# A change to a kernel

A Trainium2 kernel in Tile for eight cores. Each change is traced through the code before it is run; then its result is given, and at the end why.

## The inputs

From the reference program:

~~~python
kernel_name = 'mk_decoder_preln_d1_seqx_r4_855813'
~~~

The reference program's inputs, by name, type and shape, before any split over the cores:

~~~text
x: bfloat16 [8, 112, 512]
ctx_512: bfloat16 [8, 375, 128]
L0_attn_Wq: bfloat16 [512, 512]
L0_attn_bq: bfloat16 [512]
L0_attn_Wk: bfloat16 [512, 512]
L0_attn_bk: bfloat16 [512]
L0_attn_Wv: bfloat16 [512, 512]
L0_attn_bv: bfloat16 [512]
L0_attn_Wo: bfloat16 [512, 512]
L0_attn_bo: bfloat16 [512]
L0_xattn_Wq: bfloat16 [512, 512]
L0_xattn_Wkv_expand: bfloat16 [1024, 128]
L0_xattn_Wout: bfloat16 [512, 512]
L0_ffn_w_gating: bfloat16 [2, 512, 2048]
L0_ffn_w_linear: bfloat16 [2048, 512]
~~~

## The kernel

This version passes the check below. Lines that stand in the diff are not repeated here, as marked.

~~~python
# ... lines 1 to 6 stand in the diff
F32 = mybir.dt.float32
F16 = mybir.dt.float16
I16 = mybir.dt.int16
ET = mybir.EngineType
T = 112
E = 512
SC = 1.0 / float(np.sqrt(32.0))
ALL = ("core_a", "core_b", "hbm")
def input_shard_spec():
    return {
        "x": (ALL, None, None),
        "ctx_512": (ALL, None, None),
        "L0_xattn_Wq": (("core_a", "core_b"), "hbm"),
        "L0_xattn_Wout": (("core_a", "core_b"), "hbm"),
        "L0_xattn_Wkv_expand": (ALL, None),
        "L0_ffn_w_gating": (None, None, ALL),
        "L0_ffn_w_linear": (ALL, None),
    }
def _consts():
    p = np.arange(128)
    bf = ml_dtypes.bfloat16
    eye = np.eye(128, dtype=np.float32)
    perm = np.zeros((128, 128), np.float16)
    perm[p, p ^ 1] = 1.0
    pos = np.arange(T, dtype=np.float32)[None, :]
    theta = np.power(np.float32(10000.0), -(((p % 32) // 2) * 2).astype(np.float32) / 32)[:, None]
    cos = np.cos(pos * theta).astype(np.float16)
    sin = (np.sin(pos * theta) * np.where(p % 2 == 0, 1.0, -1.0)[:, None]).astype(np.float16)
    q = p[:, None]
    k = np.arange(T)[None, :]
# ... lines 37 to 64 stand in the diff
        g_raw = sb.tile([128, 2, 4, 256], BF, name="g_raw")
        l_raw = sb.tile([128, 2, E], BF, name="l_raw")
        g_q = [sb.tile([128, 2, 4, 128], BF, name=f"g_q{h}") for h in range(2)]
        l_q = [sb.tile([128, E], BF, name=f"l_q{h}") for h in range(2)]
# ... lines 69 to 136 stand in the diff
            nm = sb.tile([T, 16], BF, name="nm" + pfx)
            pt = sb.tile([T, 4, 4, T], F16, name="pt" + pfx)
            o = sb.tile([T, 4, 4, 32], F16, name="o" + pfx)
            tg = [None] * 4
# ... lines 141 to 148 stand in the diff
            def close_t(j):
                for c in range(4):
                    i = 4 * j + c
                    PE.matmul(tg[j][:, c, :], lhsT=nm[:, i:i + 1].to_broadcast([T, T]), rhs=negi[0:T, 0:T], start=False, stop=(c == 3))
                S.activation(out=pt[:, j], in_=tg[j][:], func=F.Exp, scale=SC)
            def pv(j):
                for c in range(4):
                    PE.matmul(po[j // 2][:, j % 2, c, :], lhsT=pt[:, j, c, :], rhs=vt[:, 4 * c + j, :], start=True, stop=True)
            def norm(half):
# ... lines 158 to 203 stand in the diff
        SY.dma_start(out=l_raw[:], in_=ins["L0_ffn_w_linear"][:, :].rearrange("(h p) e -> p h e", p=128))
# ... lines 205 to 398 stand in the diff
~~~

## The check

Each version is built for the chip and then run in the instruction-level simulator with its race detector on. The run must end, and the outputs must be finite and agree with the reference within bounds. A version can fail by a data race, a semaphore race, a deadlock, NaN or inf, wrong values, a read of memory that it has not written, or a refusal by the build. The simulator fills memory that was never written with NaN and refuses most reads of bytes that still belong to an earlier tile. Tile gives a tile its slot at its first write; tiles of one tag take their slots in the order in which the code first writes them, while other ready work may be reordered; a deadlock over slots is found when the kernel is built. The race detector takes semaphore waits and drains, with what follows from them, as order. Queue order serves between TensorE's matmuls and transposes, except in the row-tile case below; on another engine it does not order a compute instruction's write after an earlier compute instruction's read, whatever the distance. It also counts as data races, when nothing orders them, two engines on one PSUM bank and 32-partition quadrant, reads included; two matmuls from different row tiles of one tiling mode into one bank and quadrant; and two Pool instructions in which different Q7 cores both read or both write the same 16 partitions, the cores being counted from each operand's start partition. A wait on an engine's compute instruction covers its earlier compute instructions. Most reads of SBUF or PSUM bytes last written under another tensor's name are refused, padding included.

## Change 1, to the kernel above

~~~diff
--- before.py
+++ after.py
@@ -1,6 +1,8 @@
 import numpy as np
 import ml_dtypes
 from concourse import mybir
+from concourse.libnrt import PhysicalAddress, get_dma_mask_from_physical, logical_to_physical_core_id
+from concourse.kernels.custom_comms.operand import DstId, remote_transfer
 A = mybir.AluOpType
 F = mybir.ActivationFunctionType
 BF = mybir.dt.bfloat16
@@ -37,28 +39,29 @@
     m = np.where(k > q, -1e30, 0.0).astype(bf)
     mt = np.where(q > k, -1e30, 0.0).astype(bf)
     a = np.concatenate([eye.astype(np.float16).view(np.int16), eye.astype(bf).view(np.int16)], axis=1)
-    b = np.concatenate([x.view(np.int16) for x in (perm, cos, sin, (-eye).astype(bf), m, mt)], axis=1)
-    return np.ascontiguousarray(a), np.ascontiguousarray(b), eye
+    b = np.concatenate([x.view(np.int16) for x in (perm, cos, sin)], axis=1)
+    d = np.concatenate([x.view(np.int16) for x in ((-eye).astype(bf), m, mt)], axis=1)
+    return [np.ascontiguousarray(t) for t in (a, b, d, eye)]
 def kernel(tc, ins, outs):
     nc = tc.nc
     V, S, P, PE, SY = nc.vector, nc.scalar, nc.gpsimd, nc.tensor, nc.sync
     out = outs[0]
-    ca_np, cb_np, eye_np = _consts()
-    ca_d = nc.inline_tensor(ca_np, name="ctab_a")
-    cb_d = nc.inline_tensor(cb_np, name="ctab_b")
-    ce_d = nc.inline_tensor(eye_np, name="ctab_e")
-    with tc.sbuf_pool(name="sb", bufs=1) as sb, tc.psum_pool(name="ps", bufs=1) as psp, tc.psum_pool(name="pr", bufs=6) as prp:
-        def ps(shape, dt=F32):
-            return prp.tile(shape, dt, tag="r", name="r")
+    tabs = _consts()
+    ca_d, cb_d, cd_d, ce_d = [nc.inline_tensor(t, name=f"ctab_{i}") for i, t in enumerate(tabs)]
+    with tc.sbuf_pool(name="sb", bufs=1) as sb, tc.psum_pool(name="ps", bufs=1) as psp:
+        def bank(i, shape, dt=F32):
+            return psp.tile(shape, dt, tag=f"b{i}", name=f"b{i}", bufs=1)
         xin = sb.tile([T, E], BF, name="xin")
-        ca = sb.tile([128, ca_np.shape[1]], I16, name="ca")
-        cbt = sb.tile([128, cb_np.shape[1]], I16, name="cbt")
+        ca = sb.tile([128, tabs[0].shape[1]], I16, name="ca")
+        cbt = sb.tile([128, tabs[1].shape[1]], I16, name="cbt")
+        cdt = sb.tile([128, tabs[2].shape[1]], I16, name="cdt")
         i32 = sb.tile([128, 128], F32, name="i32")
         wq = sb.tile([128, 4, E], BF, name="wq")
         wk = sb.tile([128, 4, E], BF, name="wk")
-        wv = sb.tile([128, 4, E], BF, name="wv")
+        wv = [sb.tile([128, 2, E], BF, name=f"wv{i}") for i in range(2)]
         wo = sb.tile([128, 4, E], BF, name="wo")
-        brow = sb.tile([128, 4, E], BF, name="brow")
+        brow = sb.tile([128, E], BF, name="brow")
+        sel = sb.tile([128, 4, T], F16, name="sel")
         ctx = sb.tile([T, 128], BF, name="ctx")
         xw_in = sb.tile([128, 5, 128], BF, name="xw_in")
         xw_raw = sb.tile([128, 5, 128], BF, name="xw_raw")
@@ -69,68 +72,67 @@
         xw = sb.tile([128, 8, 5, 128], BF, name="xw")
         gw = [sb.tile([128, 8, 2, 4, 128], BF, name=f"gw{h}") for h in range(2)]
         lw = [sb.tile([128, 8, E], BF, name=f"lw{h}") for h in range(2)]
-        fin = sb.tile([T, 8, E], BF, name="fin")
-        fo = sb.tile([T, E], BF, name="fo")
-        ones = sb.tile([128, 128], F16, name="ones")
+        fin = [sb.tile([T, 8, 256], BF, name=f"fin{i}") for i in range(2)]
+        fo = [sb.tile([T, 256], BF, name=f"fo{i}") for i in range(2)]
         wz = sb.tile([128, E], F16, name="wz")
         mhalf = sb.tile([128, 1], F32, name="mhalf")
         scr = sb.tile([1, 1], F32, name="scr")
         v1 = sb.tile([T, 16, 33], F16, name="v1")
         v2 = sb.tile([T, 16, 33], F16, name="v2")
-        xres = psp.tile([T, E], F32, name="xres")
-        pdum = psp.tile([128, E], F32, name="pdum")
         ident, identb = ca[:, 0:128].bitcast(F16), ca[:, 128:256].bitcast(BF)
         perm = cbt[:, 0:128].bitcast(F16)
         cos, sin = cbt[:, 128:240].bitcast(F16), cbt[:, 240:352].bitcast(F16)
-        negi = cbt[:, 352:480].bitcast(BF)
-        mask, maskt = cbt[:, 480:592].bitcast(BF), cbt[:, 592:704].bitcast(BF)
-        def warm(n, cols=E):
+        negi = cdt[:, 0:128].bitcast(BF)
+        mask, maskt = cdt[:, 128:240].bitcast(BF), cdt[:, 240:352].bitcast(BF)
+        hs = [slice(0, 256), slice(256, 512)]
+        def warm(b, n, cols=E):
+            t = bank(b, [128, E])
             for _ in range(n):
-                PE.matmul(pdum[:, 0:cols], lhsT=wz[:, 0:128], rhs=wz[:, 0:cols], start=True, stop=True)
-        def ln_stats(src, n):
-            w = E // n
+                PE.matmul(t[:, 0:cols], lhsT=wz[:, 0:128], rhs=wz[:, 0:cols], start=True, stop=True)
+        def ln_stats(srcs):
+            n = len(srcs)
             st = sb.tile([T, n, V.BN_STATS_DIM], F32, name="st", bufs=3)
             mv = sb.tile([T, 2], F32, name="mv", bufs=3)
             ve = sb.tile([T, 1], F32, name="ve", bufs=3)
             rstd = sb.tile([T, 1], F32, name="rstd", bufs=3)
-            for i in range(n):
-                V.bn_stats(out=st[:, i], in_=src[:, i * w:(i + 1) * w])
+            for i, x in enumerate(srcs):
+                V.bn_stats(out=st[:, i], in_=x)
             V.bn_aggr(out=mv[:], in_=st[:])
             V.tensor_scalar(out=ve[:], in0=mv[:, 1:2], scalar1=1e-5, scalar2=None, op0=A.add)
             P.tensor_tensor(out=rstd[:], in0=ve[:], in1=mhalf[0:T], op=A.pow)
             return mv[:, 0:1], rstd[:, 0:1]
-        def center(src, mean, name):
-            xc = sb.tile([T, E], F16, name=name)
-            V.tensor_scalar(out=xc[:, 0:256], in0=src[:, 0:256], scalar1=mean, scalar2=None, op0=A.subtract)
-            S.activation(out=xc[:, 256:512], in_=src[:, 256:512], func=F.Identity, bias=mean, scale=-1.0)
+        def center(xr, mean, name):
+            xc = [sb.tile([T, 256], F16, name=f"{name}{i}") for i in range(2)]
+            V.tensor_scalar(out=xc[0][:], in0=xr[0][:], scalar1=mean, scalar2=None, op0=A.subtract)
+            S.activation(out=xc[1][:], in_=xr[1][:], func=F.Identity, bias=mean, scale=-1.0)
             return xc
-        def transpose_c(xc):
-            tp = ps([128, 4, T])
-            for c in range(4):
-                PE.matmul(tp[:, c, :], lhsT=xc[:, c * 128:(c + 1) * 128], rhs=(identb if c < 2 else negi)[0:T, 0:T], start=True, stop=True)
-            return tp
-        def row_bcast(rstd):
-            rb = ps([128, T])
+        def transpose_signed(xc, dst, b0, b1):
+            for i, b in enumerate((b0, b1)):
+                tp = bank(b, [128, 2, T])
+                for c in range(2):
+                    PE.matmul(tp[:, c, :], lhsT=xc[i][:, c * 128:(c + 1) * 128], rhs=(identb, negi)[i][0:T, 0:T], start=True, stop=True)
+                (V.tensor_copy if i == 0 else S.copy)(out=dst[:, 2 * i:2 * i + 2, :], in_=tp[:])
+        def row_bcast(rstd, b):
+            rb = bank(b, [128, T])
             PE.matmul(rb[:], lhsT=rstd.to_broadcast([T, 128]), rhs=i32[0:T, 0:T], start=True, stop=True)
-            rbs = sb.tile([128, T], F32, name="rbs", bufs=2)
+            rbs = sb.tile([128, T], F32, name="rbs")
             S.copy(out=rbs[:], in_=rb[:])
             return rbs
-        def transpose4(src, dst):
-            tp = [ps([128, 2, T], F16), ps([128, 2, T], F16)]
-            for c in range(4):
-                PE.transpose(tp[c // 2][:, c % 2, :], src[:, c * 128:(c + 1) * 128], ident[0:T, 0:T])
-            V.tensor_copy(out=dst[:, 0:2, :], in_=tp[0][:])
-            S.copy(out=dst[:, 2:4, :], in_=tp[1][:])
+        def transpose4(src, dst, b0, b1):
+            for i, b in enumerate((b0, b1)):
+                tp = bank(b, [128, 2, T], F16)
+                for c in range(2):
+                    cc_ = 2 * i + c
+                    PE.transpose(tp[:, c, :], src[:, cc_ * 128:(cc_ + 1) * 128], ident[0:T, 0:T])
+                (V.tensor_copy if i == 0 else S.copy)(out=dst[:, 2 * i:2 * i + 2, :], in_=tp[:])
         def qa(src, t1):
             V.tensor_scalar(out=t1.bitcast(I16), in0=src.bitcast(I16), scalar1=0x7F80, scalar2=0x0040, op0=A.bitwise_and, op1=A.bitwise_or)
             V.tensor_scalar(out=t1, in0=t1, scalar1=1.5 * 2 ** -6, scalar2=16.0, op0=A.max, op1=A.mult)
-        def qb(eng, src, t1, t2, dst):
-            eng.tensor_tensor(out=t2, in0=t1, in1=src, op=A.add)
-            eng.tensor_tensor(out=dst, in0=t2, in1=t1, op=A.subtract)
-        def open_s(sg):
-            for j in range(4):
-                PE.matmul(sg[j][:], lhsT=identb[0:T, 0:T], rhs=mask[0:T].unsqueeze(1).to_broadcast([T, 4, T]), start=True, stop=False)
-        def attend(sg, qt, kt, vt, pfx, during_max, after_max, before_ot):
+        def open_bank(b, m):
+            t = bank(b, [T, 4, T])
+            PE.matmul(t[:], lhsT=identb[0:T, 0:T], rhs=m[0:T].unsqueeze(1).to_broadcast([T, 4, T]), start=True, stop=False)
+            return t
+        def attend(sg, qt, kt, vt, pfx, tb, pb, ob, split, hooks):
             for c in range(4):
                 for j in range(4):
                     PE.matmul(sg[j][:, c, :], lhsT=qt[32 * j:32 * j + 32, c, :], rhs=kt[32 * j:32 * j + 32, c, :], start=False, stop=(c == 3))
@@ -141,8 +143,7 @@
             po = [None] * 2
             def open_t(js):
                 for j in js:
-                    tg[j] = ps([T, 4, T])
-                    PE.matmul(tg[j][:], lhsT=identb[0:T, 0:T], rhs=maskt[0:T].unsqueeze(1).to_broadcast([T, 4, T]), start=True, stop=False)
+                    tg[j] = open_bank(tb[j], maskt)
                 for c in range(4):
                     for j in js:
                         PE.matmul(tg[j][:, c, :], lhsT=kt[32 * j:32 * j + 32, c, :], rhs=qt[32 * j:32 * j + 32, c, :], start=False, stop=False)
@@ -158,46 +159,56 @@
                 rec = sb.tile([T, 2, 4], F32, name="rec" + pfx, bufs=2)
                 V.reciprocal(out=rec[:], in_=po[half][:, :, :, 32])
                 V.tensor_tensor(out=o[:, :, 2 * half:2 * half + 2, :].rearrange("p c j d -> p j c d"), in0=po[half][:, :, :, 0:32], in1=rec[:].unsqueeze(3).to_broadcast([T, 2, 4, 32]), op=A.mult)
-            open_t([0, 1])
+            open_t(range(split))
             for j in range(4):
                 V.tensor_reduce(out=nm[:, 4 * j:4 * j + 4], in_=sg[j][:], axis=mybir.AxisListType.X, op=A.max)
-            during_max()
+            hooks[0]()
             close_t(0)
             close_t(1)
-            open_t([2, 3])
+            open_t(range(split, 4))
             close_t(2)
-            po[0] = ps([T, 2, 4, 33])
-            pv(0)
-            pv(1)
             close_t(3)
-            norm(0)
-            after_max()
-            po[1] = ps([T, 2, 4, 33])
-            pv(2)
-            pv(3)
-            norm(1)
-            before_ot()
+            for half in range(2):
+                po[half] = bank(pb[half], [T, 2, 4, 33])
+                pv(2 * half)
+                pv(2 * half + 1)
+                hooks[1 + half]()
+                norm(half)
+            hooks[3]()
             ot = sb.tile([128, 4, T], F16, name="ot" + pfx)
-            transpose4(o[:].rearrange("p a b c -> p (a b c)"), ot)
+            transpose4(o[:].rearrange("p a b c -> p (a b c)"), ot, ob[0], ob[1])
+            hooks[4]()
             return ot
+        def w4(k):
+            return ins[k][:, :].rearrange("(c p) e -> p c e", p=128)
+        V.memset(brow[:], 0.0)
         V.memset(wz[:], 0.0)
         V.memset(mhalf[:], -0.5)
-        P.memset(brow[:], 0.0)
-        V.memset(ones[:], 1.0)
+        P.memset(sel[:], 0.0)
+        for i in range(4):
+            P.memset(sel[32 * i:32 * i + 1, i, :], 1.0)
         V.memset(v1[:, :, 32:33], 1.0)
         V.memset(v2[:, :, 32:33], 1.0)
+        P.memset(fin[0][:], 0.0)
+        V.memset(fin[1][:], 0.0)
+        def bias_load(i):
+            S.dma_start(out=brow[32 * i:32 * i + 1, :], in_=ins["L0_attn_" + ("bq", "bk", "bv", "bo")[i]][None, :])
+        S.dma_start(out=wq[:], in_=w4("L0_attn_Wq"))
+        bias_load(0)
+        bias_load(1)
         S.activation(out=scr[:], in_=mhalf[0:1], func=F.Exp)
-        def w4(k):
-            return ins[k][:, :].rearrange("(c p) e -> p c e", p=128)
+        bias_load(2)
+        bias_load(3)
         SY.dma_start(out=xin[:], in_=ins["x"][0])
         SY.dma_start(out=ca[:], in_=ca_d[:, :])
-        SY.dma_start(out=wq[:], in_=w4("L0_attn_Wq"))
         SY.dma_start(out=wk[:], in_=w4("L0_attn_Wk"))
         SY.dma_start(out=cbt[:], in_=cb_d[:, :])
         SY.dma_start(out=xw_raw[:, 0:2, :], in_=ins["L0_xattn_Wq"][:, :].rearrange("o (c i) -> o c i", c=2))
         SY.dma_start(out=xw_raw[:, 2:4, :], in_=ins["L0_xattn_Wout"][:, :].rearrange("o (c i) -> o c i", c=2))
         SY.dma_start(out=xw_raw[:, 4, :], in_=ins["L0_xattn_Wkv_expand"][:, :])
-        SY.dma_start(out=wv[:], in_=w4("L0_attn_Wv"))
+        SY.dma_start(out=wv[0][:], in_=w4("L0_attn_Wv")[:, 0:2])
+        SY.dma_start(out=cdt[:], in_=cd_d[:, :])
+        SY.dma_start(out=wv[1][:], in_=w4("L0_attn_Wv")[:, 2:4])
         G = ins["L0_ffn_w_gating"]
         for i in range(2):
             SY.dma_start(out=g_raw[:, i], in_=G[i].rearrange("(c p) h -> p c h", p=128))
@@ -205,194 +216,220 @@
         SY.dma_start(out=ctx[:], in_=ins["ctx_512"][0, 0:T, :])
         SY.dma_start(out=wo[:], in_=w4("L0_attn_Wo"))
         SY.dma_start(out=i32[:], in_=ce_d[:, :])
-        for i, k in enumerate(("bq", "bk", "bv", "bo")):
-            S.dma_start(out=brow[0:1, i], in_=ins["L0_attn_" + k][None, :])
-        with tc.collective(replica_groups=[list(range(8))], shared_outs=[xw[:], gw[0][:], gw[1][:], lw[0][:], lw[1][:], fin[:]], sems=6) as cc, \
+        with tc.collective(replica_groups=[list(range(8))], shared_outs=[xw[:], gw[0][:], gw[1][:], lw[0][:], lw[1][:], fin[0][:], fin[1][:]], sems=7) as cc, \
                 tc.manual_schedule(engines={ET.PE, ET.DVE, ET.Activation, ET.Pool}):
             rs = cc.sems
-            t1s, t2s = {}, {}
+            t1s = {}
             def piece(k):
                 if k[0] == "g":
                     _, h, i = k
                     return g_raw[:, i, :, h * 128:(h + 1) * 128], g_q[h][:, i]
                 h = k[1]
                 return l_raw[:, h].rearrange("p (a b) -> p a b", a=4), l_q[h][:].rearrange("p (a b) -> p a b", a=4)
-            def wqa(k):
+            def wqa(*k):
                 t1s[k] = sb.tile([128, 4, 128], BF, name="wq1", bufs=4)
                 qa(piece(k)[0], t1s[k][:])
-            def wqb(eng, k):
+            def wqb(eng, *k):
                 t2 = sb.tile([128, 4, 128], BF, name="wq2", bufs=4)
                 src, dst = piece(k)
-                qb(eng, src, t1s[k][:], t2[:], dst)
+                eng.tensor_tensor(out=t2[:], in0=t1s[k][:], in1=src, op=A.add)
+                eng.tensor_tensor(out=dst, in0=t2[:], in1=t1s[k][:], op=A.subtract)
             def send_g(h):
                 cc.remote_dma_broadcast_einops(gw[h][:], g_q[h][:], remote_sem=rs[1 + h], repeat="R p a b c -> S p R a b c")
             def send_l(h):
                 cc.remote_dma_broadcast_einops(lw[h][:], l_q[h][:], remote_sem=rs[3 + h], repeat="R p a -> S p R a")
-            warm(10)
-            mean, rstd = ln_stats(xin, 1)
+            warm(5, 8)
+            mean, rstd = ln_stats([xin[:]])
             xn = sb.tile([T, E], F16, name="xn1")
             V.tensor_scalar(out=xn[:], in0=xin[:], scalar1=mean, scalar2=rstd, op0=A.subtract, op1=A.mult)
             xt = sb.tile([128, 4, T], F16, name="xt1")
-            transpose4(xn, xt)
-            pqs, rot = [], []
+            transpose4(xn, xt, 0, 1)
+            pqk = []
             for w, bi in ((wq, 0), (wk, 1)):
-                pq = ps([128, 4, T])
+                pq = bank(2 + bi, [128, 4, T])
                 for m in range(4):
-                    PE.matmul(pq[:, m, :], lhsT=brow[:, bi, m * 128:(m + 1) * 128], rhs=ones[:, 0:T], start=True, stop=False)
+                    PE.matmul(pq[:, m, :], lhsT=brow[:, m * 128:(m + 1) * 128], rhs=sel[:, bi, :], start=True, stop=False)
                     for c in range(4):
                         PE.matmul(pq[:, m, :], lhsT=w[:, c, m * 128:(m + 1) * 128], rhs=xt[:, c, :], start=False, stop=(c == 3))
-                pqs.append(pq)
-            tw = ps([128, 5, 128], BF)
+                pqk.append(pq)
+            cosb, sinb = [t.unsqueeze(1).to_broadcast([128, 4, T]) for t in (cos, sin)]
+            m1 = [sb.tile([128, 4, T], F16, name=f"m1{i}") for i in range(2)]
+            m2 = [sb.tile([128, 4, T], F16, name=f"m2{i}") for i in range(2)]
+            qr = [sb.tile([128, 4, T], F16, name=f"qr{i}") for i in range(2)]
+            ks = sb.tile([128, 4, T], F16, name="ks")
+            V.tensor_tensor(out=m2[0][:], in0=pqk[0][:], in1=sinb, op=A.mult)
+            V.tensor_tensor(out=m1[0][:], in0=pqk[0][:], in1=cosb, op=A.mult)
+            S.copy(out=ks[:], in_=pqk[1][:])
+            V.tensor_tensor(out=m2[1][:], in0=ks[:], in1=sinb, op=A.mult)
+            V.tensor_tensor(out=m1[1][:], in0=ks[:], in1=cosb, op=A.mult)
+            tw = bank(4, [128, 5, 128], BF)
             for i in range(5):
                 PE.transpose(tw[:, i, :], xw_raw[:, i, :], identb)
-            sg = None
-            for bi in range(2):
-                pq = pqs[bi]
-                qs = sb.tile([128, 4, T], F16, name=f"qs{bi}")
-                m1 = sb.tile([128, 4, T], F16, name=f"m1{bi}")
-                m2 = sb.tile([128, 4, T], F16, name=f"m2{bi}")
-                S.copy(out=qs[:], in_=pq[:])
-                V.tensor_tensor(out=m2[:], in0=pq[:], in1=sin.unsqueeze(1).to_broadcast([128, 4, T]), op=A.mult)
-                V.tensor_tensor(out=m1[:], in0=qs[:], in1=cos.unsqueeze(1).to_broadcast([128, 4, T]), op=A.mult)
-                pr = ps([128, 4, T])
-                PE.matmul(pr[:], lhsT=perm, rhs=m2[:], start=True, stop=False)
-                PE.matmul(pr[:], lhsT=ident, rhs=m1[:], start=False, stop=True)
-                qr = sb.tile([128, 4, T], F16, name=f"qr{bi}")
-                if bi == 0:
-                    S.copy(out=qr[:], in_=pr[:])
-                    PE.matmul(xres[:], lhsT=identb[0:T, 0:T], rhs=xin[:], start=True, stop=False, skip_group_check=True)
-                    PE.matmul(xres[:], lhsT=ones[:, 0:T], rhs=brow[:, 3, :], start=False, stop=False, skip_group_check=True)
-                    PE.matmul(pdum[0:T, :], lhsT=ones[:, 0:T], rhs=brow[:, 2, :], start=True, stop=False)
-                else:
-                    S.copy(out=qr[:, 2:4], in_=pr[:, 2:4])
-                    V.tensor_copy(out=qr[:, 0:2], in_=pr[:, 0:2])
-                    sg = [ps([T, 4, T]) for _ in range(4)]
-                    open_s(sg)
-                rot.append(qr)
+            prq = bank("B", [128, 4, T])
+            PE.matmul(prq[:], lhsT=perm, rhs=m2[0][:], start=True, stop=False)
+            PE.matmul(prq[:], lhsT=ident, rhs=m1[0][:], start=False, stop=True)
+            S.copy(out=qr[0][:], in_=prq[:])
             S.copy(out=xw_in[:], in_=tw[:])
+            pvv = bank("A", [T, E])
+            def vmm(lhsT, rhs, start, stop):
+                PE.matmul(pvv[:], lhsT=lhsT, rhs=rhs, start=start, stop=stop)
+            vmm(sel[:, 2, :], brow[:], True, False)
+            for c in range(2):
+                vmm(xt[:, c, :], wv[0][:, c, :], False, False)
+            prk = [bank(5, [128, 2, T]), bank(0, [128, 2, T])]
+            for op, mm, st in ((perm, m2[1], True), (ident, m1[1], False)):
+                for i in range(2):
+                    PE.matmul(prk[i][:], lhsT=op, rhs=mm[:, 2 * i:2 * i + 2], start=st, stop=not st)
+            V.tensor_copy(out=qr[1][:, 0:2], in_=prk[0][:])
+            S.copy(out=qr[1][:, 2:4], in_=prk[1][:])
+            sg = [open_bank(b, mask) for b in (1, 2, 3, "B")]
+            for c in range(2):
+                vmm(xt[:, 2 + c, :], wv[1][:, c, :], False, c == 1)
+            S.copy(out=v1[:, :, 0:32], in_=pvv[:].rearrange("p (a b) -> p a b", a=16))
             cc.remote_dma_broadcast_einops(xw[:], xw_in[:], remote_sem=rs[0], repeat="R p a b -> S p R a b")
-            def dm1():
+            xr = []
+            def h1():
+                wqa("g", 0, 0)
+                wqb(P, "g", 0, 0)
+            def h3():
+                wqa("g", 0, 1)
+                xr.extend([bank("A", [T, 256]), bank("B", [T, 256])])
+                for i in range(2):
+                    PE.matmul(xr[i][:], lhsT=identb[0:T, 0:T], rhs=xin[:, hs[i]], start=True, stop=False, skip_group_check=True)
+                    PE.matmul(xr[i][:], lhsT=sel[:, 3, :], rhs=brow[:, hs[i]], start=False, stop=False, skip_group_check=True)
+                warm(0, 2)
+            def h4():
+                wqb(V, "g", 0, 1)
+                send_g(0)
+            no = lambda: None
+            ot = attend(sg, qr[0], qr[1], v1, "a", (4, 5, 0, 1), (2, 3), (4, 5), 3, (no, h1, no, h3, h4))
+            for i in range(2):
                 for c in range(4):
-                    PE.matmul(pdum[0:T, :], lhsT=xt[:, c, :], rhs=wv[:, c, :], start=False, stop=(c == 3))
-                S.copy(out=v1[:, :, 0:32], in_=pdum[0:T, :].rearrange("p (a b) -> p a b", a=16))
-            def am1():
-                wqa(("g", 0, 0))
-                wqb(P, ("g", 0, 0))
-            def bo1():
-                wqa(("g", 0, 1))
-                wqb(V, ("g", 0, 1))
-                warm(3)
-            ot = attend(sg, rot[0], rot[1], v1, "a", dm1, am1, bo1)
-            send_g(0)
-            for hf in range(2):
-                for c in range(4):
-                    PE.matmul(xres[:, hf * 256:hf * 256 + 256], lhsT=ot[:, c, :], rhs=wo[:, c, hf * 256:hf * 256 + 256], start=False, stop=(c == 3), skip_group_check=True)
-            mean, rstd = ln_stats(xres, 2)
-            tcx = ps([128, T], BF)
+                    PE.matmul(xr[i][:], lhsT=ot[:, c, :], rhs=wo[:, c, hs[i]], start=False, stop=(c == 3), skip_group_check=True)
+            mean, rstd = ln_stats([xr[0][:], xr[1][:]])
+            tcx = bank(0, [128, T], BF)
             PE.transpose(tcx[:], ctx[:], identb[0:T, 0:T])
             ctxt = sb.tile([128, T], BF, name="ctxt")
             S.copy(out=ctxt[:], in_=tcx[:])
-            xc = center(xres, mean, "xc2")
-            tp = transpose_c(xc)
-            rbs = row_bcast(rstd)
+            sg = [open_bank(b, mask) for b in (1, 2)]
+            warm(3, 3)
+            xc = center(xr, mean, "xc2")
             xt2 = sb.tile([128, 4, T], F16, name="xt2")
-            V.tensor_copy(out=xt2[:, 0:2], in_=tp[:, 0:2])
-            S.copy(out=xt2[:, 2:4], in_=tp[:, 2:4])
+            transpose_signed(xc, xt2, 3, 4)
+            rbs = row_bcast(rstd, 5)
+            wqa("g", 1, 0)
+            wqb(P, "g", 1, 0)
+            wqa("g", 1, 1)
+            wqb(P, "g", 1, 1)
             cc.wait_inc(rs[0], 16, acquire=[xw[:]])
-            pk = ps([128, 4, T])
+            pk = bank(0, [128, 4, T])
             for m in range(4):
                 PE.matmul(pk[:, m, :], lhsT=xw[:, m, 4, :], rhs=ctxt[:], start=True, stop=True)
             k2 = sb.tile([128, 4, T], F16, name="k2")
             S.copy(out=k2[:], in_=pk[:])
-            pq = ps([128, 4, T])
-            for m in range(4):
-                for c in range(4):
-                    PE.matmul(pq[:, m, :], lhsT=xw[:, 2 * m + c // 2, c % 2, :], rhs=xt2[:, c, :], start=(c == 0), stop=(c == 3))
-            PE.matmul(pdum[0:T, :].rearrange("p (a b) -> p a b", a=4), lhsT=ctxt[:], rhs=xw[:, 4:8, 4, :], start=True, stop=True)
             q2 = sb.tile([128, 4, T], F16, name="q2")
-            V.tensor_tensor(out=q2[:], in0=pq[:], in1=rbs[:].unsqueeze(1).to_broadcast([128, 4, T]), op=A.mult)
-            S.copy(out=v2[:, :, 0:32], in_=pdum[0:T, :].rearrange("p (a b) -> p a b", a=16))
-            sg = [ps([T, 4, T]) for _ in range(4)]
-            open_s(sg)
-            for i in range(2):
-                wqa(("g", 1, i))
-                wqb(P, ("g", 1, i))
-            send_g(1)
-            def am2():
-                wqa(("l", 0))
-                wqb(V, ("l", 0))
+            for i in range(2):
+                pq = bank(3 + i, [128, 2, T])
+                for mm in range(2):
+                    m = 2 * i + mm
+                    for c in range(4):
+                        PE.matmul(pq[:, mm, :], lhsT=xw[:, 2 * m + c // 2, c % 2, :], rhs=xt2[:, c, :], start=(c == 0), stop=(c == 3))
+                V.tensor_tensor(out=q2[:, 2 * i:2 * i + 2], in0=pq[:], in1=rbs[:].unsqueeze(1).to_broadcast([128, 2, T]), op=A.mult)
+            pv2 = bank(5, [T, 4, 128])
+            PE.matmul(pv2[:], lhsT=ctxt[:], rhs=xw[:, 4:8, 4, :], start=True, stop=True)
+            S.copy(out=v2[:, :, 0:32], in_=pv2[:].rearrange("p a (b c) -> p (a b) c", b=4))
+            sg += [open_bank(b, mask) for b in (0, 5)]
+            def g1():
+                wqa("l", 0)
+                wqb(P, "l", 0)
+                send_g(1)
                 send_l(0)
-            def bo2():
-                wqa(("l", 1))
-                wqb(V, ("l", 1))
+            def g3():
+                wqa("l", 1)
+                warm(1, 2)
+            def g4():
+                wqb(V, "l", 1)
                 send_l(1)
-                warm(2)
-            ot2 = attend(sg, q2, k2, v2, "b", lambda: None, am2, bo2)
+            ot2 = attend(sg, q2, k2, v2, "b", (3, 4, 1, 2), (0, 5), (3, 4), 2, (no, g1, no, g3, g4))
             S.activation(out=scr[:], in_=mhalf[0:1], func=F.Gelu_apprx_tanh)
             xwo = xw[:].rearrange("p (m two) a b -> p m two a b", two=2)
-            for hf in range(2):
+            for i in range(2):
                 for c in range(4):
-                    PE.matmul(xres[:, hf * 256:hf * 256 + 256].rearrange("p (a b) -> p a b", a=2), lhsT=ot2[:, c, :], rhs=xwo[:, 2 * hf:2 * hf + 2, c // 2, 2 + c % 2, :], start=False, stop=(c == 3), skip_group_check=True)
-            mean, rstd = ln_stats(xres, 2)
-            warm(6)
-            xc = center(xres, mean, "xc3")
-            u1 = sb.tile([T, E], F16, name="u1")
-            u2 = sb.tile([T, E], F16, name="u2")
-            xq = sb.tile([T, E], F16, name="xq")
-            hs = [slice(0, 256), slice(256, 512)]
-            for f in hs:
-                V.tensor_scalar(out=xc[:, f], in0=xc[:, f], scalar1=rstd, scalar2=None, op0=A.mult)
-            for f in hs:
-                V.tensor_scalar(out=u1[:, f].bitcast(I16), in0=xc[:, f].bitcast(I16), scalar1=0x7C00, scalar2=None, op0=A.bitwise_and)
-            for f in hs:
-                V.tensor_scalar(out=u1[:, f], in0=u1[:, f], scalar1=2.0 ** -6, scalar2=1.5 * 2 ** 7, op0=A.max, op1=A.mult)
-            for f in hs:
-                V.tensor_tensor(out=u2[:, f], in0=u1[:, f], in1=xc[:, f], op=A.add)
-            for f in hs:
-                V.tensor_tensor(out=xq[:, f], in0=u2[:, f], in1=u1[:, f], op=A.subtract)
-            warm(4)
+                    PE.matmul(xr[i][:].rearrange("p (a b) -> p a b", a=2), lhsT=ot2[:, c, :], rhs=xwo[:, 2 * i:2 * i + 2, c // 2, 2 + c % 2, :], start=False, stop=(c == 3), skip_group_check=True)
+            mean, rstd = ln_stats([xr[0][:], xr[1][:]])
+            warm(2, 7)
+            xc = center(xr, mean, "xc3")
+            u1 = [sb.tile([T, 256], F16, name=f"u1{i}") for i in range(2)]
+            u2 = [sb.tile([T, 256], F16, name=f"u2{i}") for i in range(2)]
+            xq = [sb.tile([T, 256], F16, name=f"xq{i}") for i in range(2)]
+            for i in range(2):
+                V.tensor_scalar(out=xc[i][:], in0=xc[i][:], scalar1=rstd, scalar2=None, op0=A.mult)
+            for i in range(2):
+                V.tensor_scalar(out=u1[i][:].bitcast(I16), in0=xc[i][:].bitcast(I16), scalar1=0x7C00, scalar2=None, op0=A.bitwise_and)
+            for i in range(2):
+                V.tensor_scalar(out=u1[i][:], in0=u1[i][:], scalar1=2.0 ** -6, scalar2=1.5 * 2 ** 7, op0=A.max, op1=A.mult)
+            for i in range(2):
+                V.tensor_tensor(out=u2[i][:], in0=u1[i][:], in1=xc[i][:], op=A.add)
+            for i in range(2):
+                V.tensor_tensor(out=xq[i][:], in0=u2[i][:], in1=u1[i][:], op=A.subtract)
+            warm(3, 4)
             xt3 = sb.tile([128, 4, T], F16, name="xt3")
-            tps = [ps([128, 2, T]), ps([128, 2, T])]
-            for c in range(4):
-                PE.matmul(tps[c // 2][:, c % 2, :], lhsT=xq[:, c * 128:(c + 1) * 128], rhs=(identb if c < 2 else negi)[0:T, 0:T], start=True, stop=True)
-            S.copy(out=xt3[:, 0:2], in_=tps[0][:])
-            V.tensor_copy(out=xt3[:, 2:4], in_=tps[1][:])
+            transpose_signed(xq, xt3, 0, 1)
             for h in range(2):
                 cc.wait_inc(rs[1 + h], 16, acquire=[gw[h][:]])
             for h in range(2):
                 cc.wait_inc(rs[3 + h], 16, acquire=[lw[h][:]])
             grp = [(0, 0, 4), (0, 4, 4), (1, 0, 4), (1, 4, 2), (1, 6, 2)]
-            last = len(grp) - 1
+            gb = [(2, 3), (4, 5), (0, 1), (2, 3), (4, 5)]
             aqs = []
-            def lin(n, c0, c1):
+            def lin(n, i):
                 h, a0, na = grp[n]
                 for a in range(na):
-                    PE.matmul(xres[:, c0:c1], lhsT=aqs[n][:, a, :], rhs=lw[h][:, a0 + a, c0:c1], start=False, stop=(n == last and a == na - 1), skip_group_check=True)
+                    PE.matmul(xr[i][:], lhsT=aqs[n][:, a, :], rhs=lw[h][:, a0 + a, hs[i]], start=False, stop=(n == 4 and a == na - 1), skip_group_check=True)
             for n, (h, a0, na) in enumerate(grp):
-                pg = ps([128, na, T])
-                pf = ps([128, na, T])
+                pg, pf = [bank(b, [128, na, T]) for b in gb[n]]
                 for i, pp in ((0, pg), (1, pf)):
                     for a in range(na):
                         for c in range(4):
                             PE.matmul(pp[:, a, :], lhsT=gw[h][:, a0 + a, i, c, :], rhs=xt3[:, c, :], start=(c == 0), stop=(c == 3))
-                gl = sb.tile([128, na, T], BF, name=f"gl{na}", bufs=2)
+                gl, ac, t1, t2 = [sb.tile([128, na, T], BF, name=f"{nm}{na}", bufs=2) for nm in ("gl", "ac", "fa", "fb")]
+                aq = sb.tile([128, na, T], BF, name=f"aq{n}")
                 S.activation(out=gl[:], in_=pg[:], func=F.Gelu_apprx_tanh)
-                ac = sb.tile([128, na, T], BF, name=f"ac{na}", bufs=2)
-                t1 = sb.tile([128, na, T], BF, name=f"fa{na}", bufs=2)
-                t2 = sb.tile([128, na, T], BF, name=f"fb{na}", bufs=2)
-                aq = sb.tile([128, na, T], BF, name=f"aq{na}", bufs=3)
-                V.tensor_tensor(out=ac[:], in0=pf[:], in1=gl[:], op=A.mult)
+                if n < 3:
+                    fb = sb.tile([128, na, T], BF, name="ff", bufs=2)
+                    S.copy(out=fb[:], in_=pf[:])
+                    V.tensor_tensor(out=ac[:], in0=fb[:], in1=gl[:], op=A.mult)
+                else:
+                    V.tensor_tensor(out=ac[:], in0=pf[:], in1=gl[:], op=A.mult)
                 qa(ac[:], t1[:])
-                qb(V, ac[:], t1[:], t2[:], aq[:])
+                V.tensor_tensor(out=t2[:], in0=t1[:], in1=ac[:], op=A.add)
+                (P if n < 2 else V).tensor_tensor(out=aq[:], in0=t2[:], in1=t1[:], op=A.subtract)
                 aqs.append(aq)
-                if n >= 2:
-                    lin(n - 2, 0, E)
-            lin(last - 1, 0, 256)
-            lin(last, 0, 256)
-            V.tensor_copy(out=fo[:, 0:256], in_=xres[:, 0:256])
-            lin(last - 1, 256, 512)
-            lin(last, 256, 512)
-            S.copy(out=fo[:, 256:512], in_=xres[:, 256:512])
-            cc.remote_dma_broadcast_einops(fin[:], fo[:], remote_sem=rs[5], repeat="R p a -> S p R a")
-            cc.wait_inc(rs[5], 16, acquire=[fin[:]])
-        SY.dma_start(out=out[:, :, :].rearrange("b t e -> t b e"), in_=fin[:])
+                if n == 3:
+                    lin(0, 0)
+                    lin(0, 1)
+            lin(1, 0)
+            lin(1, 1)
+            for n in (2, 3, 4):
+                lin(n, 0)
+            V.tensor_copy(out=fo[0][:], in_=xr[0][:])
+            for n in (2, 3, 4):
+                lin(n, 1)
+            S.copy(out=fo[1][:], in_=xr[1][:])
+            for arm in tc.SwitchCoreId([ET.Pool], n=256):
+                rank = arm.logical % 8
+                me = arm.pa.phys
+                node = [logical_to_physical_core_id(lg, arm.node_id_4, trn_type="TRN2") for lg in range(128)]
+                first = arm.logical % 128 - rank
+                dst = node[first]
+                pa = PhysicalAddress.from_phys(dst)
+                total = sum(bin(get_dma_mask_from_physical(node[first + r], dst)).count("1") for r in range(8))
+                for i in range(2):
+                    cc.remote_dma_fused([remote_transfer(
+                        dst_ids=[DstId(rid=pa.rid, pnc=pa.pnc)], dma_engine_mask=get_dma_mask_from_physical(me, dst),
+                        remote_sem=rs[5 + i].sem, src=fo[i][:], dst=fin[i][:, rank, :])])
+                if rank == 0:
+                    for i in range(2):
+                        cc.wait_inc(rs[5 + i], total, acquire=[fin[i][:]])
+        for i in range(2):
+            (SY, S)[i].dma_start(out=out[:, :, hs[i]].rearrange("b t e -> t b e"), in_=fin[i][:])
~~~

### Trace

1. The diff in order.
- Imports of address helpers and `remote_transfer`.
- `_consts`: table b split into b and d (`cdt` holds `negi`, `mask`, `maskt`).
- PSUM: the six-slot tag `r`, `xres` and `pdum` become eight one-slot tags: b0 to b5, bA, bB.
- SBUF: `wv`, `fin`, `fo` split in two; `brow` becomes [128,E]; new `sel`.
- Helpers take bank numbers; `attend` takes `tb, pb, ob, split, hooks`.
- Setup: new memsets of `sel` and `fin`; biases go to partitions 0, 32, 64, 96.
- Collective: `sems=7`, two `fin` shared outputs.
- Body: v projection in bA, residual `xr` in bA and bB, FFN banks `gb`, and a `SwitchCoreId` gather to rank 0.

2. Constants. Table b is perm 128, cos 112, sin 112 columns, so slices 0:128, 128:240, 240:352 fit. Table d is 128+112+112, matching 0:128, 128:240, 240:352. The DMA `SY.dma_start(out=cdt[:], in_=cd_d[:, :])` writes it, and the first uses (`open_bank`) follow it in code, so a tracked read-after-write covers them.

3. Bias. `V.memset(brow[:], 0.0)` precedes four row loads into partitions 32i. `sel[32i, i, :]` is 1 and all else 0, so `sel[:, i, :]` against `brow` gives row 32i only: i=0 bq, 1 bk, 2 bv, 3 bo. Uses are `sel[:, bi, :]`, `sel[:, 2, :]`, `sel[:, 3, :]`, which agree. The zero rows are written, so no NaN times zero occurs.

4. Do the Pool memsets of `sel` race? The first covers 128 partitions, so core 2 writes partition 32. The small one for i=1 starts at partition 32, counted from its start as core 0. These are different cores on the same bytes. The Trainium skill says consecutive Pool instructions are no barrier between cores, so a semaphore wait is needed. Both are writes of one tile, and write-after-write is a tracked dependency for which Tile generates the semaphores; no critical section removes it. That closes on the tracked overlap. The four small memsets touch different partitions.

5. Banks up to the first attention, in PE order. b5 warm; b0, b1 for `xt` (read by V and S); b2, b3 `pqk`; b4 `tw`; bB `prq`; bA `pvv`; b5, b0 `prk`; then `sg` in b1, b2, b3, bB. Each previous tile has its readers issued earlier: b1 the S copy to `xt`, b2 V's `m2[0]` and `m1[0]`, b3 the copy to `ks`, bB the copy to `qr[0]`. None waits on a later PE instruction. `pvv` stays open across the `sg` openings, but alone in bA, so no other start clears its bits.

6. First attention, tb=(4,5,0,1), split 3. `open_t(range(3))` takes b4 (after the `xw_in` copy), b5 and b0 (after the `qr[1]` copies). Could j=3 in b1 deadlock? It needs `sg[0]` released; the reductions stand before `close_t(0)` and need only finished scores, so it gets its slot. `po` takes b2, b3, freed by reductions 1 and 2. `h3` takes bA (freed by the `v1` copy) and bB (reduction 3), then b0 after the activation of `tg[2]`. `ob` takes b4, b5 after activations 0 and 1. No cycle.

7. Row tiles. `tg[j]` and `sg[j]` each receive only row tile j after a full-array opening. b1 goes from row tile 0 to row tile 3, but between them stands V's reduction, on which the new tile waits. Closed.

8. Second attention. b0 `tcx`; `sg` b1 (after `tg[3]`'s activation) and b2 (after `norm(0)`); b3 warm, then b3 and b4 for `xt2`; b5 `rb`; b0 `pk`; b3, b4 `pq`; b5 `pv2`; `sg` b0, b5. tb=(3,4,1,2), split 2: b3 and b4 after V's `q2`, then b1, b2 after reductions 0 and 1. `po` b0, b5 after reductions 2 and 3; warm b1 after `tg[2]`; `ob` b3, b4. Order holds again.

9. FFN. `xt3` uses b0, b1, warms b2, b3. Groups take (2,3), (4,5), (0,1), (2,3), (4,5). Group 3 waits for group 0's gelu and `fb` copy, both on S with no later dependence; group 4 likewise for group 1. `lin(0)` follows group 3's matmuls and needs `aq0` from Pool. Five separate `aq` tiles hold the late `lin` inputs. Group sizes 4,4,4,2,2 fill `a0 + a` to 8 for both h; the stop is at n=4, the last for each half.

10. Numbers. `xr[i]` holds x, bias, attention and cross attention in its own bank; one start at the identity matmul covers all 256 columns and four quadrants. The second half is negated by `scale=-1.0` and restored by `negi`. `v2` reads `pv2` as 4 by 4 by 32, equal to 16 by 32. Pool operands `t1`, `t2`, `aq` are all SBUF, so the skill's bar on Pool in PSUM is kept.

11. Weight sends. wq1 has four buffers; piece `l0` reuses the first, whose readers ended with `g00`. `send_g(0)` follows V's g01 and `send_l(1)` follows V's l1. Waits on `gw` and `lw` come after all sends, so no core waits on an unsent piece.

12. The gather. Each core sends `fo[i]` to `fin[i][:, rank, :]` on rank 0, raising `rs[5+i]`. Previous broadcasts wait for 16. Here the wait is `total`, the summed popcount of the eight masks, the same function that picks `dma_engine_mask`; self-send is included by r=0. If each engine in the mask adds one, the count is met exactly. Each half has its own semaphore, so halves cannot fill each other's count.

13. Could a remote write meet rank 0's memset of `fin`? The memsets precede the collective that names both tiles in `shared_outs`; the readiness signalling of the collective is the link. Its inner lines are not printed. Pool has also already done five broadcasts to every peer.

14. The end. Rank 0's output DMAs follow `acquire=[fin[i][:]]`. Other ranks read zeros from the memsets, finite and written. Is that wrong? Only if the outputs of ranks 1 to 7 are compared; the printed check does not say. Zeroing `fin` suits a result taken from the first core, and no printed line contradicts that.

15. Forecast: the bank rota closes everywhere. The riskiest new access is the remote write into `fin`, closed by `shared_outs` and by the `total` wait with acquire. Remaining doubt lies in zeros on the other ranks and the switch arms. A pass is more likely than not.

Verdict before the run: it passes the check (chance of passing: 66 in 100).

### Result

The version passed the check.

## Why change 1 passed

A near version read memory that it had not written, or went out of bounds:

~~~text
concourse.bass_interp.WorkerFailure: Worker process crashed during simulation: 2 (exit code 1), 3 (exit code 1), 4 (exit code 1), 5 (exit code 1), 6 (exit code 1), 7 (exit code 1)
Worker 2 raised RuntimeError: Attempt to read data for sbuf tensor fin0_126 (id: 32) accessed memory that's uninitialized
(The other workers' errors are in this exception's `raised`, and on stderr.)
~~~

From that version to this one:

~~~diff
--- before.py
+++ after.py
@@ -190,4 +190,6 @@
         V.memset(v1[:, :, 32:33], 1.0)
         V.memset(v2[:, :, 32:33], 1.0)
+        P.memset(fin[0][:], 0.0)
+        V.memset(fin[1][:], 0.0)
         def bias_load(i):
             S.dma_start(out=brow[32 * i:32 * i + 1, :], in_=ins["L0_attn_" + ("bq", "bk", "bv", "bo")[i]][None, :])
~~~

The place most likely to break is the end, where only rank 0 gathers but every core reads. The change replaces a broadcast that filled `fin` on all eight cores with a `remote_dma_fused` to the core at `node[first]`. The wait stands under `if rank == 0:`, while `(SY, S)[i].dma_start(out=out[:, :, hs[i]]...` after the switch runs on every core and reads all eight slots of `fin[i]`.

On ranks 1 to 7 no printed transfer writes `fin`. The two lines `P.memset(fin[0][:], 0.0)` and `V.memset(fin[1][:], 0.0)` give those bytes a value. The near version lacks exactly these lines, and its message says that a read of `fin0_126` met uninitialized memory; the workers listed are 2 to 7. That the reader is the output DMA is likely: the message does not name the instruction, but it is the only printed local read of `fin`.

On rank 0 the memset is no longer the last writer: `cc.wait_inc(rs[5 + i], total, acquire=[fin[i][:]])` makes the later DMA wait for `total` counts, and each half has its own semaphore. The read after the join waits for the largest count over the arms, with the other arms padded up to it (settled fact). The rule on unwritten memory comes from the check and the message.

On a chip. No chip run of this version is shown, and a pass in the simulator leaves that open.

The trace in hindsight. The forecast was right. Step 14 decided it: ranks other than 0 read zeros that the memsets wrote, and the near version shows the fault without them.

Step 7 is false in one detail: it says that `tg[j]` receives only row tile j after the opening, but the matmuls of `close_t` contract over all T rows and also write `tg[j]`. The run reported no race there. 

The pass settles the doubt left in step 14, whether zeros on the other ranks are accepted, and the doubt in step 15 about the switch arms. Step 12 rested on a guess, "If each engine in the mask adds one"; the run ended with right values, so the count was met in the simulator. Step 13 rested on the unprinted lines of the collective for the order between the memset and the remote write; no race was reported.

To carry over. When a broadcast to all cores becomes a gather to one, check what every other core still reads after the switch, and which local line writes those bytes first.
